# A change to a kernel

A Trainium2 kernel in raw Bass for eight cores. Each change is traced through the code before it is run; then its result is given, and at the end why.

## The inputs

From the reference program:

~~~python
kernel_name = 'mk_decoder_preln_d1_seqx_r8_67efe1'
~~~

The reference program's inputs, by name, type and shape, before any split over the cores:

~~~text
x: float32 [8, 256, 128]
ctx_1024: float32 [8, 256, 128]
mask_SxS2_ff0: float32 [256, 256]
L0_attn_qk_w: float32 [128, 256]
L0_attn_qk_b: float32 [256]
L0_attn_v_w: float32 [128, 128]
L0_attn_cproj_w: float32 [128, 128]
L0_attn_resid_gain: float32 [1, 16, 1, 1]
L0_attn_skip_gain: float32 [1, 16, 1, 1]
L0_attn_centre_gain: float32 [1, 16, 1, 1]
L0_xattn_qkv_base_w: float32 [384, 384]
L0_xattn_qkv_spline_w: float32 [384, 384, 8]
L0_xattn_qkv_scaler: float32 [384, 384]
L0_xattn_out_base_w: float32 [128, 128]
L0_xattn_out_spline_w: float32 [128, 128, 8]
L0_xattn_out_scaler: float32 [128, 128]
L0_ffn_w_gate: int32 [384, 128]
L0_ffn_w_up: int32 [384, 128]
L0_ffn_w_down: int32 [128, 384]
~~~

## The kernel

This version passes the check below. Parts that the changes do not touch are left out, as marked.

~~~python
from contextlib import ExitStack
import numpy as np
import concourse.bass as bass
from concourse import mybir
from concourse.alu_op_type import AluOpType as ALU
ACT = mybir.ActivationFunctionType
F32 = mybir.dt.float32
F32R = mybir.dt.float32r
BF16 = mybir.dt.bfloat16
I32 = mybir.dt.int32
AX = mybir.AxisListType
CORES, S, D, H = 8, 256, 128, 16
P = 128
NT = S // P
HD = D // H
HL = 4
HG = H // HL
ROWS = P // HL
NB = 8
KP = NB + 1
# ... lines 21 to 24 left out
H_GRID = 0.4
# ... lines 26 to 65 left out
class Event:
    def __init__(self, sem, per=1, unit=1):
        self.sem, self.per, self.unit = sem, per, unit
    def at(self, t, n=None):
        return (t * self.per + (self.per if n is None else n)) * self.unit
def build(nc, a, out):
    with ExitStack() as ctx:
        def sb(name, shape, dt=F32):
            return ctx.enter_context(nc.sbuf_tensor(name, shape, dt))
        def sem(name):
            return ctx.enter_context(nc.semaphore(name))
        def event(name, per=1, unit=1):
            return Event(sem(name), per, unit)
        def await_(eng, ev, t, n=None):
            eng.wait_ge(ev.sem, ev.at(t, n))
        banks = [ctx.enter_context(nc.psum_tensor(f"bank{n}", [P, 512], F32)) for n in range(8)]
# ... lines 82 to 117 left out
        ld_spl = [[sem(f"ld_spl{r}_{k}") for k in range(4)] for r in range(3)]
# ... lines 119 to 128 left out
        def warm_up(pe, n, bank, start=True):
            for _ in range(n):
                nc.tensor.matmul(bank[:], idle_in[:, 0:P], idle_in[:], start=start, stop=True, skip_group_check=True)
        class Norm:
            def __init__(self, name, bank_of):
                self.bank_of = bank_of
                self.v = [sb(f"{name}_v{t}", [P, 15]) for t in range(NT)]
                self.xn = [sb(f"{name}_xn{t}", [P, D]) for t in range(NT)]
                self.xt = sb(f"{name}_xt", [P, NT, P])
                self.step = [sem(f"{name}_step{t}") for t in range(NT)]
                self.normed = event(name + "_normed")
                self.turned = event(name + "_turned")
                self.out = event(name + "_out")
            def dve_step(self, dve, t, n):
                v = self.v[t]
                stats, mean_var, mean, var = v[:, 0:6], v[:, 6:8], v[:, 6:7], v[:, 7:8]
                v_eps, r0, w, cubic, r1, prod, r2 = (v[:, c:c + 1] for c in range(8, 15))
                if n:
                    dve.wait_ge(self.step[t], n)
                if n == 0:
                    nc.vector.bn_stats(stats, x[:, t]).then_inc(self.step[t], 1)
                elif n == 1:
                    nc.vector.bn_aggr(mean_var, stats).then_inc(self.step[t], 1)
                elif n == 2:
                    nc.vector.tensor_scalar(v_eps, var, EPS, None, ALU.add).then_inc(self.step[t], 1)
                elif n == 3:
                    nc.vector.tensor_scalar(r0.bitcast(I32), v_eps.bitcast(I32), -0.5, RSQRT_MAGIC, ALU.mult, ALU.add).then_inc(self.step[t], 1)
                elif n == 4:
                    nc.vector.tensor_scalar(w, r0, v_eps, r0, ALU.mult, ALU.mult).then_inc(self.step[t], 1)
                elif n == 5:
                    nc.vector.tensor_scalar(cubic, w, 10.0 / 3.0, w, ALU.subtract, ALU.mult).then_inc(self.step[t], 1)
                elif n == 6:
                    nc.vector.tensor_scalar(r1, cubic, 5.0, r0, ALU.add, ALU.mult).then_inc(self.step[t], 1)
                elif n == 7:
                    nc.vector.tensor_scalar(prod, r1, v_eps, r1, ALU.mult, ALU.mult).then_inc(self.step[t], 1)
                elif n == 8:
                    nc.vector.tensor_scalar(r2, prod, 3.0 / CUBIC**2, r1, ALU.subtract, ALU.mult).then_inc(self.step[t], 1)
                else:
                    nc.vector.tensor_scalar(self.xn[t][:], x[:, t], mean, r2, ALU.subtract, ALU.mult).then_inc(self.normed.sem, 1)
            def dve_steps(self, dve, t, steps):
                for n in steps:
                    self.dve_step(dve, t, n)
# ... lines 171 to 185 left out
        class Attention:
            def __init__(self, name, units, sign, score_banks, turn_banks, values_bank, out_banks, flip_places, act_outs, values_free):
# ... lines 188 to 202 left out
                self.e_done = sem(name + "_e_done")
# ... lines 204 to 213 left out
            def heads_upto(self, u):
                return sum(len(ls) for _, _, ls, _ in self.units[:u])
# ... lines 216 to 232 left out
            def pe_scores_free(self, pe, units):
                t, g, ls, nk = self.units[units[-1]]
                before = units[-1] - len(self.score_banks)
                if before >= 0:
                    pe.wait_ge(self.e_done, self.heads_upto(before + 1))
                self.pe_wait_q(pe, t, ls)
                await_(pe, self.k_ready, nk - 1)
            def act_exp(self, act, u):
                t, g, ls, nk = self.units[u]
                width = nk * P
                if u >= len(probs):
                    await_(act, self.t_ready, u - len(probs))
                for n, l in enumerate(ls):
                    h = g * HL + l
                    self.act_wait_max(act, u, n)
                    at = slice(n * width, (n + 1) * width)
                    nc.scalar.activation(probs[u % len(probs)][:, at], self.score_bank(u)[:, at], ACT.Exp,
                                         bias=self.row_max[t][:, h:h + 1], scale=self.sign).then_inc(self.e_done, 1)
            def pe_turn(self, pe, u):
                t, g, ls, nk = self.units[u]
                before = u - len(self.turn_banks)
                if before >= 0:
                    self.wait_out(pe, before)
                o = self.turn_bank(u)
                for n in range(len(ls)):
                    pe.wait_ge(self.e_done, self.heads_upto(u) + n + 1)
                    for kt in range(nk):
                        c = (kt * len(ls) + n) * P
                        last = nc.tensor.transpose(o[:, c:c + P], probs[u % len(probs)][:, (n * nk + kt) * P:(n * nk + kt + 1) * P], ident)
                last.then_inc(self.t_ready.sem, 1)
# ... lines 263 to 270 left out
            def dve_out(self, dve, u):
                dst, src = self.out_parts(u)
                self.wait_keys_free(dve, u)
                await_(dve, self.t_ready, u)
                nc.vector.tensor_copy(dst, src).then_inc(self.out_by_dve, 1)
# ... lines 276 to 286 left out
            def pe_values(self, pe, t, g):
                for u, unit in enumerate(self.units):
                    if unit[0:2] == (t, g):
                        self.wait_out(pe, u)
                        nk = unit[3]
                if g == 0:
                    await_(pe, self.v_ready, nk - 1)
                    if t:
                        pe.wait_ge(*self.values_free)
                elif g == HG // 2:
                    await_(pe, self.pv_out, t, 1)
                for kt in range(nk):
                    for l in range(HL):
                        last = nc.tensor.matmul(self.values_bank[l * ROWS:(l + 1) * ROWS, g * P:(g + 1) * P],
                                                self.v_aug[:, kt, g * HL + l, :], self.keys_of(t, g)[:, kt, l, :],
                                                start=(kt == 0), stop=(kt == nk - 1), tile_position=(0, l * ROWS), skip_group_check=True)
                last.then_inc(self.pv.sem, 1)
            def act_values(self, act, t, half):
                groups = slice(half * 2, half * 2 + 2)
                await_(act, self.pv, t, half * 2 + 2)
                nc.scalar.activation(o_group[t][:, groups].rearrange("p g q -> p (g q)"), self.values_bank[:, half * 2 * P:(half + 1) * 2 * P],
                                     ACT.Copy).then_inc(self.pv_out.sem, 1)
# ... lines 309 to 315 left out
            def dve_divide(self, dve, t):
                await_(dve, self.o_turned, t)
                o = self.out_banks[t][:].rearrange("p (h r) -> p h r", h=H)
                nc.vector.reciprocal(rsum[t][:], o[:, :, HD]).then_inc(self.o_rsum.sem, 1)
                await_(dve, self.o_rsum, t)
                nc.vector.tensor_tensor(o_tok[t][:].rearrange("p (h d) -> p h d", h=H), o[:, :, 0:HD],
                                        rsum[t][:].unsqueeze(2).broadcast_to([P, H, HD]), ALU.mult).then_inc(self.o_norm.sem, 1)
# ... lines 323 to 326 left out
            def act_flip_out(self, act, t):
                bank, c = self.flip_places[t]
                await_(act, self.flipped, t)
                nc.scalar.activation(self.o_feat[:, t], bank[:, c:c + P], ACT.Copy).then_inc(self.flipped_out.sem, 1)
        q_by_dve, q_by_act = sem("q_by_dve"), sem("q_by_act")
        class SelfAttention(Attention):
# ... lines 333 to 335 left out
            def pe_masks(self, pe, *units):
                pe.wait_ge(ld["masks"], 16)
                for u in units:
                    t, g, ls, nk = self.units[u]
# ... lines 340 to 342 left out
            def pe_scores(self, pe, *units):
                self.pe_scores_free(pe, units)
                if units[0] >= len(self.score_banks):
                    self.pe_masks(pe, *units)
                self.pe_products(units, False)
            def dve_max(self, dve, u):
                t, g, ls, nk = self.units[u]
# ... lines 350 to 355 left out
        class CrossAttention(Attention):
            def pe_wait_q(self, pe, t, ls):
                await_(pe, self.q_ready, t, ls[-1] + 1)
            def pe_scores(self, pe, *units):
                self.pe_scores_free(pe, units)
                self.pe_products(units, True)
            def dve_max(self, dve, u):
                t, g, ls, nk = self.units[u]
                await_(dve, self.s_ready, u)
                o = self.score_bank(u)[:].rearrange("p (n k) -> p n k", n=len(ls))
                for n, l in enumerate(ls):
                    h = g * HL + l
                    nc.vector.tensor_tensor_reduce(o[:, n, :], o[:, n, :], mask_q[:, t], -1.0, -LEAST, ALU.add, ALU.min,
                                                   self.row_max[t][:, h:h + 1]).then_inc(self.s_max, 1)
# ... lines 370 to 376 stand in the diff
                self.u, self.far, self.near = temps or [[sb(f"{name}_{n}{t}", [P, 4, P]) for t in range(NT)] for n in ("u", "far", "near")]
                self.planes = planes or [sb(f"{name}_planes{t}", [P, KP, P]) for t in range(NT)]
                self.folded = event(name + "_folded", groups)
                self.distance = event(name + "_distance", groups)
                self.clipped = event(name + "_clipped", 2 * groups)
                self.squared = event(name + "_squared", 2)
                self.cubed = event(name + "_cubed", 4)
                self.basis = event(name + "_basis", 2)
# ... lines 385 to 390 stand in the diff
                return slice(n * self.per, (n + 1) * self.per)
            def act_tanh(self, act, t):
                act.wait_ge(*self.ready_in(t))
                nc.scalar.activation(self.planes[t][:, NB], self.source(t), ACT.Tanh, scale=0.5).then_inc(self.tanh_out.sem, 1)
            def act_fold(self, act, t, n):
                act.wait_ge(*self.ready_in(t))
                for k in range(4)[self.at(n)]:
                    last = nc.scalar.activation(self.u[t][:, k], self.source(t), ACT.Abs, bias=col(f"fold{k}"), scale=1.0 / H_GRID)
                last.then_inc(self.folded.sem, 1)
            def act_distance(self, act, t, n):
                u = self.u[t][:, self.at(n)]
                await_(act, self.folded, t, n + 1)
                nc.scalar.activation(u, u, ACT.Abs, bias=col("minus2")).then_inc(self.distance.sem, 1)
            def act_clip(self, act, t, n):
                u = self.u[t][:, self.at(n)]
                await_(act, self.distance, t, n + 1)
                for buf, reach in ((self.far, "plus2"), (self.near, "plus1")):
                    nc.scalar.activation(buf[t][:, self.at(n)], u, ACT.Relu, bias=col(reach), scale=-1.0).then_inc(self.clipped.sem, 1)
# ... lines 409 to 415 stand in the diff
            def pool_silu(self, pool, t):
                await_(pool, self.tanh_out, t)
                gated = self.planes[t][:, NB]
# ... lines 419 to 424 stand in the diff
                await_(dve, self.squared, t, i + 1)
                nc.vector.scalar_tensor_tensor(out=far, in0=far2, scalar=1.0 / 6.0, in1=far, op0=ALU.mult, op1=ALU.mult).then_inc(self.cubed.sem, 1)
                nc.vector.scalar_tensor_tensor(out=near2, in0=near2, scalar=4.0 / 6.0, in1=near, op0=ALU.mult, op1=ALU.mult).then_inc(self.cubed.sem, 1)
# ... lines 428 to 435 stand in the diff
                for n, k in enumerate(range(4)[self.part(i)]):
                    for plane, side in ((k, ALU.is_lt), (k + 4, ALU.is_ge)):
                        nc.vector.scalar_tensor_tensor(out=self.planes[t][:, plane], in0=self.source(t), scalar=H_GRID * (k - 1.5),
                                                       in1=basis[:, n], op0=side, op1=ALU.mult).then_inc(self.masked.sem, 1)
            def pe_wait(self, pe, t, n):
                if self.order[n] == NB:
                    await_(pe, self.silu, t)
                else:
                    await_(pe, self.masked, t, n + 1 - (n > self.order.index(NB)))
        x2_added = event("x2_added")
        norm1 = Norm("norm1", [banks[7], banks[5]])
        norm2 = Norm("norm2", [banks[6], banks[4]])
        norm3 = Norm("norm3", [banks[5], banks[6]])
        all_lanes, lane_pairs = tuple(range(HL)), [(0, 1), (2, 3)]
        def by_lanes(t):
            return [(t, g, ls, NT) for ls in lane_pairs for g in range(HG)]
        self_att = SelfAttention("self", [(0, g, all_lanes, 1) for g in range(HG)] + by_lanes(1),
                                 1.0, [*banks[0:3], banks[6]], banks[3:5], banks[5], [banks[5], banks[3]], [(banks[5], 0), (banks[5], 0)],
                                 (6, 10), (x2_added.sem, 1))
        cross = CrossAttention("cross", by_lanes(0) + by_lanes(1),
                               -1.0, [banks[5], banks[0], *banks[6:8], banks[1]], banks[3:5], banks[2], [banks[2], banks[0]],
                               [(banks[2], 0), (banks[0], 0)], (2, 3, 6, 7, 10, 11, 14), None)
        cross.values_free = (cross.flipped_out.sem, 1)
# ... lines 459 to 470 stand in the diff
        k_projected = sem("k_projected")
        v_done = sem("v_done")
        centre_out = sem("centre_out")
        extra = event("extra")
        extra_out = event("extra_out")
        self_proj = event("self_proj")
        q_bank, k_bank = [banks[3], banks[5]], banks[4]
        v_bank = banks[7][:].rearrange("p (t n d) -> p t n d", t=NT, n=2)
        extra_bank = banks[7]
        proj_place = [banks[5][:, P:2 * P]] * NT
# ... lines 481 to 488 left out
        kan_bank = [banks[0], banks[1]]
        rot_bank = [[banks[5], banks[3]], [banks[4], banks[7]]]
        kan_v = [banks[2][:, t * P:(t + 1) * P] for t in range(NT)]
# ... lines 492 to 494 left out
        out_place = [banks[6][:, 0:P], banks[3][:, 0:P]]
# ... lines 496 to 504 left out
        gate_bank, up_bank, down_bank = [banks[4], banks[2]], [banks[1], banks[0]], [banks[7], banks[3]]
        with nc.Block() as block:
            @block.sync
            def _(sp):
# ... lines 509 to 537 left out
            def _(pool):
# ... lines 539 to 544 left out
                nc.gpsimd.tensor_scalar(lane_bias[:], scaled_lanes, bias_q, None, ALU.mult).then_inc(lane_bias_set, 1)
                pool.wait_ge(ld["attn"], 16)
                for n, dst in ((0, wv2[:, 0]), (1, wv2[:, 1]), (2, wv_skip[:])):
                    nc.gpsimd.tensor_tensor(dst.rearrange("p (h d) -> p h d", d=HD), vw.rearrange("p (h d) -> p h d", d=HD),
                                            gains[:, n, :].unsqueeze(2).broadcast_to([P, H, HD]), ALU.mult).then_inc(small_w, 1)
                def scale(r, c, dst, done):
                    pool.wait_ge(ld_spl[r][c % 4], 16)
                    nc.gpsimd.tensor_tensor(dst, spl[:, r, c], scaler[:, r], ALU.mult).then_inc(done, 1)
                pool.wait_ge(ld["scaler"], 16)
                for i, c in enumerate(PLANE_ORDER):
# ... lines 555 to 558 left out
                    nc.gpsimd.tensor_tensor(kan_w(1, c), kan_w(1, c), spl[:, 2, c], ALU.add).then_inc(kan_w_ready[1], 1)
                    if i == 3:
                        pool.wait_ge(ld["base"], 16)
                        nc.gpsimd.tensor_tensor(base[:, 1], base[:, 1], base[:, 2], ALU.add).then_inc(base_summed, 1)
                        pool.wait_ge(base_summed, 1)
                        nc.gpsimd.tensor_scalar(kan_w(1, NB), base[:, 1], 0.5, None, ALU.mult).then_inc(kan_w_ready[1], 1)
                pool.wait_ge(ld["scaler_x"], 16)
                for c in STEPS:
                    if c == NB:
                        nc.gpsimd.tensor_scalar(kan_w(0, NB), base[:, 0], 0.5, None, ALU.mult).then_inc(kan_w_ready[0], 1)
# ... lines 569 to 571 left out
                nc.gpsimd.tensor_scalar(kan_wo[:, NB], out_w[:, NB], 0.5, None, ALU.mult).then_inc(out_w_ready, 1)
                for c in range(2):
                    nc.gpsimd.tensor_tensor(kan_wo[:, c], out_w[:, c], out_w[:, KP], ALU.mult).then_inc(out_w_ready, 1)
# ... lines 575 to 580 left out
                for l in range(HL):
                    nc.gpsimd.tensor_scalar(cross.q[:, l, 1], q_roped[:, 1], col(f"lane{l}"), None, ALU.mult).then_inc(cross.q_ready.sem, 1)
                for c in range(2, NB):
                    nc.gpsimd.tensor_tensor(kan_wo[:, c], out_w[:, c], out_w[:, KP], ALU.mult).then_inc(out_w_ready, 1)
                pool.wait_ge(ld["ffn"], 16)
                nc.gpsimd.tensor_scalar(ffn_w[:], ffn_i[:], float(np.float32(1.0 / 127.0)), None, ALU.mult).then_inc(ffn_ready, 1)
# ... lines 587 to 589 left out
            def _(act):
# ... lines 591 to 638 left out
                for u in range(4, 6):
                    self_att.act_exp(act, u)
                self_att.act_values(act, 0, 0)
                self_att.act_exp(act, 6)
                self_att.act_values(act, 0, 1)
                self_att.act_exp(act, 7)
                ctx_kan.act_square(act, 0, 0)
                ctx_kan.act_fold(act, 1, 0)
                self_att.act_out(act, 6)
                self_att.act_exp(act, 8)
                self_att.act_flip_out(act, 0)
                ctx_kan.act_distance(act, 1, 0)
                for u in range(9, 11):
                    self_att.act_exp(act, u)
                act.wait_ge(ctx_kan.masked.sem, 4)
                ctx_kan.act_square(act, 0, 1)
                self_att.act_exp(act, 11)
                self_att.act_values(act, 1, 0)
                self_att.act_out(act, 10)
                ctx_kan.act_clip(act, 1, 0)
                self_att.act_values(act, 1, 1)
                act.wait_ge(ctx_kan.masked.sem, NB)
                ctx_kan.act_square(act, 1, 0)
                norm2.act(act, 0)
                x_kan.act_fold(act, 0, 0)
                self_att.act_flip_out(act, 1)
                x_kan.act_distance(act, 0, 0)
                x_kan.act_clip(act, 0, 0)
                act.wait_ge(ctx_kan.masked.sem, NB + 4)
                ctx_kan.act_square(act, 1, 1)
                act.wait_ge(self_att.e_done, self_att.heads_upto(len(self_att.units)))
                await_(act, norm2.out, 0)
                x_kan.act_square(act, 0, 0)
                norm2.act(act, 1)
                x_kan.act_fold(act, 0, 1)
                x_kan.act_distance(act, 0, 1)
                x_kan.act_clip(act, 0, 1)
                act.wait_ge(ctx_kan.masked.sem, 2 * NB)
                x_kan.act_square(act, 0, 1)
                ctx_kan.act_tanh(act, 0)
                ctx_kan.act_tanh(act, 1)
                x_kan.act_tanh(act, 0)
                for n in range(2):
                    x_kan.act_fold(act, 1, n)
                    x_kan.act_distance(act, 1, n)
                    x_kan.act_clip(act, 1, n)
                    act.wait_ge(x_kan.masked.sem, 4 * (n + 1))
                    x_kan.act_square(act, 1, n)
# ... lines 687 to 706 stand in the diff
                cross.act_out(act, 10)
                cross.act_exp(act, 13)
                cross.act_out(act, 11)
# ... lines 710 to 735 stand in the diff
                    gate(t)
            @block.tensor
            def _(pe):
                def project():
                    pe.wait_ge(ld["qk_w"], 16)
                    await_(pe, norm1.out, NT - 1)
                    xt = norm1.xt[:].rearrange("p t q -> p (t q)")
                    nc.tensor.matmul(k_bank[:, 0:S], qk_w[:, P:2 * P], xt, start=True, stop=True).then_inc(k_projected, 1)
                    for bank in q_bank:
                        nc.tensor.matmul(bank[:, 0:S], qk_w[:, 0:P], xt, start=True, stop=True).then_inc(q_projected, 1)
# ... lines 746 to 762 left out
                def project_out(t):
                    await_(pe, self_att.flipped_out, t)
                    nc.tensor.matmul(proj_place[t], extra_t[:, t], w_proj, start=True, stop=False)
                    nc.tensor.matmul(proj_place[t], self_att.o_feat[:, t], w_proj, start=False, stop=True).then_inc(self_proj.sem, 1)
                def kan_qk(source, w, t, steps):
                    o = kan_bank[t]
                    for i in steps:
                        c = STEPS[i]
                        source.pe_wait(pe, t, i)
                        pe.wait_ge(kan_w_ready[w], i + 1)
                        for n in range(2):
                            last = nc.tensor.matmul(o[:, n * P:(n + 1) * P], kan_w(w, c)[:, n * D:(n + 1) * D], source.planes[t][:, c],
                                                    start=(source is ctx_kan and i == n == 0), stop=False, skip_group_check=True)
                    if source is x_kan and i == NB:
                        last.then_inc(kan_done.sem, 1)
                def kan_values(source, w, t, steps):
                    for i in steps:
                        c = STEPS[i]
                        source.pe_wait(pe, t, i)
                        pe.wait_ge(kan_w_ready[w], i + 1)
                        last = nc.tensor.matmul(kan_v[t], source.planes[t][:, c], kan_w(w, c)[:, 2 * D:3 * D],
                                                start=(source is ctx_kan and i == t == 0), stop=False, skip_group_check=True)
                    if source is x_kan and i == NB:
                        last.then_inc(kan_v_done.sem, 1)
                def rotate(t, s):
                    pe.wait_ge(ld["rope"], 16)
                    await_(pe, sin_done, t, 2 - s)
                    nc.tensor.matmul(rot_bank[t][s][:, 0:P], rope_rot, qk_sin[:, t, s * P:(s + 1) * P],
                                     start=True, stop=True).then_inc(rotated.sem, 1)
                def output(t, steps):
                    pe.wait_ge(out_w_ready, NB + 1)
                    for i in steps:
                        c = STEPS[i]
                        out_kan.pe_wait(pe, t, i)
                        last = nc.tensor.matmul(out_place[t], out_kan.planes[t][:, c], kan_wo[:, c, :],
                                                start=(i == 0), stop=(i == KP - 1), skip_group_check=True)
                        if i == KP - 1:
                            last.then_inc(out_done.sem, 1)
                def widen(n, t):
                    pe.wait_ge(ffn_ready, 1)
                    await_(pe, norm3.out, t)
                    bank, done = ((gate_bank[t], gate_done), (up_bank[t], up_done))[n]
                    for f in range(FT):
                        last = nc.tensor.matmul(bank[:, f * P:(f + 1) * P], ffn_w[:, n, f * P:(f + 1) * P], norm3.xt[:, t],
                                                start=True, stop=True)
                    last.then_inc(done.sem, 1)
                def down(t):
                    await_(pe, h_done, t)
                    for f in range(FT):
                        last = nc.tensor.matmul(down_bank[t][:, 0:D], h[t][:, f, :], ffn_w[:, 2, f * P:(f + 1) * P],
                                                start=(f == 0), stop=(f == FT - 1))
                    last.then_inc(down_done.sem, 1)
# ... lines 815 to 832 left out
                for g in range(2):
                    self_att.pe_values(pe, 0, g)
                self_att.pe_turn(pe, 4)
                for g in range(2, 4):
                    self_att.pe_values(pe, 0, g)
                for u in range(5, 7):
                    self_att.pe_turn(pe, u)
                self_att.pe_scores(pe, 8, 9, 10, 11)
                self_att.pe_turn_out(pe, 0)
                self_att.pe_turn(pe, 7)
                self_att.pe_flip(pe, 0)
                self_att.pe_turn(pe, 8)
                project_out(0)
                self_att.pe_turn(pe, 9)
                self_att.pe_values(pe, 1, 0)
                self_att.pe_turn(pe, 10)
                self_att.pe_values(pe, 1, 1)
                self_att.pe_turn(pe, 11)
                warm_up(pe, 2, banks[2])
                for g in (2, 3):
                    self_att.pe_values(pe, 1, g)
# ... lines 854 to 862 left out
                kan_values(ctx_kan, 1, 0, range(0, 4))
                norm2.pe(pe, 1)
                kan_qk(ctx_kan, 1, 1, range(5, 9))
                kan_values(ctx_kan, 1, 0, range(5, 9))
                kan_qk(x_kan, 0, 0, range(0, 4))
                kan_values(ctx_kan, 1, 1, range(0, 4))
                kan_qk(ctx_kan, 1, 0, [4])
                kan_values(ctx_kan, 1, 0, [4])
                kan_qk(ctx_kan, 1, 1, [4])
                kan_qk(x_kan, 0, 0, range(4, 9))
                kan_values(ctx_kan, 1, 1, range(4, 5))
                kan_qk(x_kan, 0, 1, range(0, 5))
                for s in (1, 0):
                    rotate(0, s)
                kan_values(ctx_kan, 1, 1, range(5, 7))
                kan_qk(x_kan, 0, 1, range(5, 9))
                kan_values(ctx_kan, 1, 1, range(7, 9))
                rotate(1, 1)
# ... lines 881 to 897 stand in the diff
                cross.pe_values(pe, 0, 1)
                cross.pe_turn(pe, 7)
                cross.pe_turn(pe, 8)
                cross.pe_values(pe, 0, 2)
                cross.pe_turn(pe, 9)
                cross.pe_values(pe, 0, 3)
                cross.pe_scores(pe, 12, 13, 14, 15)
# ... lines 905 to 941 stand in the diff
                    dve.wait_ge(q_projected, 1)
                    for l in range(HL // 2):
                        nc.vector.tensor_scalar(self_att.q[:, l].rearrange("p t q -> p (t q)"), q_bank[0][:, 0:S], bias_q, col(f"scaled_lane{l}"),
                                                ALU.add, ALU.mult).then_inc(q_by_dve, 1)
                def centre():
                    await_(dve, self_att.v_ready, NT - 1)
                    nc.vector.tensor_copy(v_centre[:], v_bank[:, :, 1]).then_inc(centre_out, 1)
                def residual(t, done, place, added):
                    await_(dve, done, t)
                    nc.vector.tensor_tensor(x[:, t], x[:, t], place, ALU.add).then_inc(added.sem, 1)
                    await_(dve, added, t)
                def rope_sides(t, s):
                    at = slice(s * P, (s + 1) * P)
                    dve.wait_ge(ld["rope"], 16)
                    await_(dve, kan_done, t)
                    nc.vector.tensor_tensor(qk_sin[:, t, at], kan_bank[t][:, at], sin[:, t, at], ALU.mult).then_inc(sin_done.sem, 1)
                    nc.vector.tensor_tensor(qk_cos[:, t, at], kan_bank[t][:, at], cos[:, t, at], ALU.mult).then_inc(cos_done.sem, 1)
                def rope_sum(t, s, dst, done):
                    await_(dve, rotated, t, 2 - s)
                    await_(dve, cos_done, t, 2 - s)
                    nc.vector.tensor_tensor(dst, rot_bank[t][s][:, 0:P], qk_cos[:, t, s * P:(s + 1) * P], ALU.add).then_inc(done.sem, 1)
                def gated(t):
                    await_(dve, silu_done, t)
                    await_(dve, up_done, t)
                    nc.vector.tensor_tensor(h[t].rearrange("p f q -> p (f q)"), h[t].rearrange("p f q -> p (f q)"), up_bank[t][:, 0:FT * P],
                                            ALU.mult).then_inc(h_done.sem, 1)
# ... lines 968 to 973 left out
                self_att.dve_out(dve, 0)
                centre()
                self_att.dve_out(dve, 1)
                self_att.dve_out(dve, 2)
                self_att.dve_max(dve, 4)
                self_att.dve_out(dve, 3)
                for u in range(5, 8):
                    self_att.dve_max(dve, u)
                self_att.dve_out(dve, 4)
                self_att.dve_out(dve, 5)
# ... lines 984 to 986 left out
                self_att.dve_divide(dve, 0)
# ... lines 988 to 994 left out
                self_att.dve_out(dve, 8)
                norm2.dve_steps(dve, 0, range(2, 4))
                ctx_kan.dve_cubes(dve, 0, 1)
                norm2.dve_steps(dve, 0, range(4, 6))
                self_att.dve_out(dve, 9)
                norm2.dve_steps(dve, 0, range(6, 8))
                ctx_kan.dve_basis(dve, 0, 1)
                norm2.dve_steps(dve, 0, range(8, 10))
                ctx_kan.dve_planes(dve, 0, 1)
                self_att.dve_out(dve, 11)
                ctx_kan.dve_cubes(dve, 1, 0)
                ctx_kan.dve_basis(dve, 1, 0)
                self_att.dve_divide(dve, 1)
                ctx_kan.dve_planes(dve, 1, 0)
                residual(1, self_proj, proj_place[1], x2_added)
                norm2.dve_steps(dve, 1, range(0, 3))
                ctx_kan.dve_cubes(dve, 1, 1)
                norm2.dve_steps(dve, 1, range(3, 6))
                ctx_kan.dve_basis(dve, 1, 1)
                norm2.dve_steps(dve, 1, range(6, 10))
                ctx_kan.dve_planes(dve, 1, 1)
                for i in range(2):
                    x_kan.dve_cubes(dve, 0, i)
                    x_kan.dve_basis(dve, 0, i)
                    x_kan.dve_planes(dve, 0, i)
                x_kan.dve_cubes(dve, 1, 0)
                x_kan.dve_basis(dve, 1, 0)
                x_kan.dve_planes(dve, 1, 0)
                for s in (1, 0):
                    rope_sides(0, s)
                x_kan.dve_cubes(dve, 1, 1)
                x_kan.dve_basis(dve, 1, 1)
                x_kan.dve_planes(dve, 1, 1)
# ... lines 1028 to 1032 left out
                dve.wait_ge(ld["mask_q"], 16)
                cross.dve_max(dve, 0)
                rope_sum(1, 0, q_roped[:, 1], roped)
                for u in range(1, 4):
                    cross.dve_max(dve, u)
                for first_unit in (0, 4, 8):
                    cross.dve_out(dve, first_unit)
                    cross.dve_out(dve, first_unit + 1)
                    cross.dve_max(dve, first_unit + 4)
                    if first_unit == 8:
# ... lines 1043 to 1069 stand in the diff
                    residual(t, down_done, down_bank[t][:, 0:D], y_added)
def laid_out(inputs, core):
    i = {n: np.asarray(v) for n, v in inputs.items()}
    def heads(w):
        return w.reshape(H, 3, HD, *w.shape[1:]).swapaxes(0, 1).reshape(w.shape)
    def tiles(m):
        return m.reshape(NT, P, -1).transpose(1, 0, 2).reshape(P, -1)
    def pieces(w):
        w = np.moveaxis(w, 0, -1)
        return np.moveaxis(w.reshape(-1, P, *w.shape[1:]), 0, 1)
# ... lines 1080 to 1109 left out
~~~

## The check

Each version is built for the chip and then run in the instruction-level simulator with its race detector on. The run must end, and the outputs must be finite and agree with the reference within bounds. A version can fail by a data race, a semaphore race, a deadlock, NaN or inf, wrong values, a read of memory that it has not written, or a refusal by the build. The simulator fills memory that was never written with NaN and refuses most reads of bytes that still belong to an earlier tile.

## Change 1, to the kernel above

~~~diff
--- before.py
+++ after.py
@@ -370,7 +370,7 @@
             def act_wait_max(self, act, u, n):
                 act.wait_ge(self.s_max, self.heads_upto(u + 1))
         class Splines:
-            def __init__(self, name, source, ready, groups, squares, temps=None, planes=None):
+            def __init__(self, name, source, ready, groups, squares, temps=None, planes=None, by_dve=()):
                 self.source, self.ready_in = source, ready
                 self.groups, self.per = groups, 4 // groups
                 self.squares = squares
@@ -385,6 +385,9 @@
                 self.tanh_out = event(name + "_tanh_out")
                 self.gated = event(name + "_gated")
                 self.silu = event(name + "_silu")
+                self.by_dve = by_dve
+                self.fold_step, self.clipped_by_dve = ([[sem(f"{name}_{n}{t}{i}") if (t, i) in by_dve else None for i in range(2)] for t in range(NT)]
+                                                       for n in ("fold_step", "clipped_by_dve"))
                 self.masked = event(name + "_masked", NB)
                 self.order = STEPS
             def at(self, n):
@@ -409,7 +412,10 @@
             def part(self, i):
                 return slice(2 * i, 2 * i + 2)
             def act_square(self, act, t, i):
-                await_(act, self.clipped, t, 2 * (i * self.groups // 2 + 1))
+                if (t, i) in self.by_dve:
+                    act.wait_ge(self.clipped_by_dve[t][i], 2)
+                else:
+                    await_(act, self.clipped, t, 2 * (i * self.groups // 2 + 1))
                 for buf, square in zip((self.far, self.near), self.squares(t, i)):
                     last = nc.scalar.activation(square, buf[t][:, self.part(i)], ACT.Square)
                 last.then_inc(self.squared.sem, 1)
@@ -419,6 +425,22 @@
                 nc.gpsimd.tensor_tensor(gated, gated, self.source(t), ALU.mult).then_inc(self.gated.sem, 1)
                 await_(pool, self.gated, t)
                 nc.gpsimd.tensor_tensor(gated, gated, self.source(t), ALU.add).then_inc(self.silu.sem, 1)
+            def dve_clip(self, dve, t, i):
+                at = self.part(i)
+                u, far, near = (buf[t][:, at] for buf in (self.u, self.far, self.near))
+                step = self.fold_step[t][i]
+                dve.wait_ge(*self.ready_in(t))
+                for k in range(4)[at]:
+                    nc.vector.tensor_scalar(self.u[t][:, k], self.source(t), 1.0 / H_GRID, 1.5 - k, ALU.mult, ALU.add).then_inc(step, 1)
+                dve.wait_ge(step, 2)
+                nc.vector.scalar_tensor_tensor(out=u, in0=u, scalar=-1.0, in1=u, op0=ALU.mult, op1=ALU.max).then_inc(step, 1)
+                dve.wait_ge(step, 3)
+                nc.vector.tensor_scalar(u, u, 2.0, None, ALU.subtract).then_inc(step, 1)
+                dve.wait_ge(step, 4)
+                nc.vector.scalar_tensor_tensor(out=u, in0=u, scalar=-1.0, in1=u, op0=ALU.mult, op1=ALU.max).then_inc(step, 1)
+                dve.wait_ge(step, 5)
+                nc.vector.tensor_scalar(near, u, 1.0, 0.0, ALU.subtract, ALU.min).then_inc(self.clipped_by_dve[t][i], 1)
+                nc.vector.tensor_scalar(far, u, 2.0, 0.0, ALU.subtract, ALU.min).then_inc(self.clipped_by_dve[t][i], 1)
             def dve_cubes(self, dve, t, i):
                 far, near = self.far[t][:, self.part(i)], self.near[t][:, self.part(i)]
                 far2, near2 = self.squares(t, i)
@@ -428,8 +450,9 @@
             def dve_basis(self, dve, t, i):
                 far = self.far[t][:, self.part(i)]
                 basis, cube = self.squares(t, i)
+                wide, narrow = (cube, far) if (t, i) in self.by_dve else (far, cube)
                 await_(dve, self.cubed, t, 2 * i + 2)
-                nc.vector.tensor_tensor(basis, far, cube, ALU.subtract).then_inc(self.basis.sem, 1)
+                nc.vector.tensor_tensor(basis, wide, narrow, ALU.subtract).then_inc(self.basis.sem, 1)
             def dve_planes(self, dve, t, i):
                 basis, _ = self.squares(t, i)
                 await_(dve, self.basis, t, i + 1)
@@ -459,12 +482,10 @@
         def beside(*parts):
             halves = [bank[:].rearrange("p (n k q) -> p n k q", n=2, k=2) for bank in parts]
             return lambda t, i: (halves[i][:, 0], halves[i][:, 1])
-        def in_planes(planes):
-            return lambda t, i: (planes[t][:, 2 * i:2 * i + 2], planes[t][:, 4 + 2 * i:6 + 2 * i])
         ctx_kan = Splines("ctx_kan", lambda t: ctx_t[:, t * P:(t + 1) * P], lambda t: (ld["ctx"], 16), 1, beside(banks[7], banks[7]))
         x_kan = Splines("x_kan", lambda t: norm2.xt[:, t], lambda t: (norm2.out.sem, t + 1), 2, beside(banks[6], banks[7]))
-        out_kan = Splines("out_kan", lambda t: cross.o_feat[:, t], lambda t: (cross.flipped_out.sem, t + 1), 2, in_planes(x_kan.planes),
-                          temps=(ctx_kan.u, ctx_kan.far, ctx_kan.near), planes=ctx_kan.planes)
+        out_kan = Splines("out_kan", lambda t: cross.o_feat[:, t], lambda t: (cross.flipped_out.sem, t + 1), 2, beside(banks[5], banks[1]),
+                          temps=(ctx_kan.u, ctx_kan.far, ctx_kan.near), planes=ctx_kan.planes, by_dve=((0, 0), (0, 1), (1, 1)))
         v_centre = sb("v_centre", [P, NT, D])
         extra_t = sb("extra_t", [P, NT, P])
         q_projected = sem("q_projected")
@@ -687,20 +708,20 @@
                     if n == 0:
                         x_kan.act_tanh(act, 1)
                 q_copies(0)
-                for u in range(4):
+                for u in range(5):
                     cross.act_exp(act, u)
                 cross.act_out(act, 2)
-                cross.act_exp(act, 4)
+                cross.act_exp(act, 5)
                 cross.act_out(act, 3)
-                cross.act_exp(act, 5)
+                cross.act_exp(act, 6)
                 v_to_sbuf()
-                for u in range(6, 8):
-                    cross.act_exp(act, u)
+                cross.act_exp(act, 7)
+                cross.act_exp(act, 8)
                 cross.act_out(act, 6)
-                cross.act_exp(act, 8)
+                cross.act_exp(act, 9)
                 cross.act_values(act, 0, 0)
                 cross.act_out(act, 7)
-                for u in range(9, 12):
+                for u in range(10, 12):
                     cross.act_exp(act, u)
                 cross.act_values(act, 0, 1)
                 cross.act_exp(act, 12)
@@ -710,26 +731,21 @@
                 cross.act_exp(act, 14)
                 cross.act_flip_out(act, 0)
                 cross.act_exp(act, 15)
-                out_kan.act_fold(act, 0, 0)
-                out_kan.act_distance(act, 0, 0)
                 cross.act_out(act, 14)
-                out_kan.act_clip(act, 0, 0)
-                cross.act_values(act, 1, 0)
-                out_kan.act_square(act, 0, 0)
-                cross.act_values(act, 1, 1)
-                out_kan.act_fold(act, 0, 1)
-                out_kan.act_distance(act, 0, 1)
-                out_kan.act_clip(act, 0, 1)
+                out_kan.act_tanh(act, 0)
+                act.wait_ge(cross.e_done, cross.heads_upto(len(cross.units)))
+                for i in range(2):
+                    out_kan.act_square(act, 0, i)
+                    cross.act_values(act, 1, i)
                 cross.act_flip_out(act, 1)
-                out_kan.act_square(act, 0, 1)
-                out_kan.act_tanh(act, 0)
-                for n in range(2):
-                    out_kan.act_fold(act, 1, n)
-                    out_kan.act_distance(act, 1, n)
-                    out_kan.act_clip(act, 1, n)
-                    out_kan.act_square(act, 1, n)
-                    if n == 0:
-                        out_kan.act_tanh(act, 1)
+                out_kan.act_fold(act, 1, 0)
+                out_kan.act_distance(act, 1, 0)
+                out_kan.act_clip(act, 1, 0)
+                act.wait_ge(out_kan.masked.sem, 4)
+                out_kan.act_square(act, 1, 0)
+                out_kan.act_tanh(act, 1)
+                act.wait_ge(out_kan.masked.sem, NB)
+                out_kan.act_square(act, 1, 1)
                 bring_silu()
                 for t in range(NT):
                     norm3.act(act, t)
@@ -881,17 +897,19 @@
                 pe.wait_ge(ld["mask_q"], 16)
                 await_(pe, cos_done, NT - 1)
                 cross.pe_scores(pe, 0, 1, 2, 3)
+                rotate(1, 0)
                 kan_values(x_kan, 0, 0, range(0, 6))
-                rotate(1, 0)
+                cross.pe_turn(pe, 0)
                 kan_values(x_kan, 0, 0, range(6, 9))
                 await_(pe, roped, NT - 1)
-                cross.pe_turn(pe, 0)
-                kan_values(x_kan, 0, 1, range(0, 3))
                 cross.pe_turn(pe, 1)
                 cross.pe_scores(pe, 4, 5, 6, 7)
-                kan_values(x_kan, 0, 1, range(3, 9))
-                for u in range(2, 6):
-                    cross.pe_turn(pe, u)
+                cross.pe_turn(pe, 2)
+                cross.pe_turn(pe, 3)
+                kan_values(x_kan, 0, 1, range(0, 5))
+                cross.pe_turn(pe, 4)
+                kan_values(x_kan, 0, 1, range(5, 9))
+                cross.pe_turn(pe, 5)
                 cross.pe_scores(pe, 8, 9, 10, 11)
                 cross.pe_values(pe, 0, 0)
                 cross.pe_turn(pe, 6)
@@ -905,37 +923,30 @@
                 cross.pe_turn_out(pe, 0)
                 cross.pe_turn(pe, 10)
                 cross.pe_turn(pe, 11)
-                cross.pe_turn(pe, 12)
                 cross.pe_flip(pe, 0)
-                cross.pe_turn(pe, 13)
-                cross.pe_turn(pe, 14)
-                cross.pe_values(pe, 1, 0)
-                cross.pe_values(pe, 1, 1)
-                cross.pe_turn(pe, 15)
-                cross.pe_values(pe, 1, 2)
-                cross.pe_values(pe, 1, 3)
+                for u in range(12, 16):
+                    cross.pe_turn(pe, u)
+                for g in range(HG):
+                    cross.pe_values(pe, 1, g)
                 cross.pe_turn_out(pe, 1)
-                warm_up(pe, 2, banks[7])
-                output(0, range(0, 3))
+                output(0, range(0, 2))
                 cross.pe_flip(pe, 1)
-                output(0, range(3, 4))
-                warm_up(pe, 2, banks[7])
+                output(0, range(2, 4))
                 for i in range(4, KP):
+                    warm_up(pe, 1, banks[7])
                     output(0, range(i, i + 1))
+                for i in range(KP):
                     warm_up(pe, 1, banks[7])
-                for i in range(KP):
                     output(1, range(i, i + 1))
-                    if i < KP - 2:
-                        warm_up(pe, 1, banks[7])
+                warm_up(pe, 4, banks[7])
                 norm3.pe(pe, 0)
-                for n in range(2):
-                    widen(n, 0)
-                down(0)
-                warm_up(pe, 6, banks[6])
+                widen(0, 0)
                 norm3.pe(pe, 1)
+                widen(1, 0)
                 for n in range(2):
                     widen(n, 1)
-                down(1)
+                for t in range(NT):
+                    down(t)
             @block.vector
             def _(dve):
                 def self_q_copies():
@@ -1043,27 +1054,32 @@
                         cross.dve_divide(dve, 0)
                     for u in range(first_unit + 5, first_unit + 8):
                         cross.dve_max(dve, u)
-                for u in (12, 13, 15):
-                    cross.dve_out(dve, u)
+                cross.dve_out(dve, 12)
+                cross.dve_out(dve, 13)
+                out_kan.dve_clip(dve, 0, 0)
+                cross.dve_out(dve, 15)
+                out_kan.dve_clip(dve, 0, 1)
                 out_kan.dve_cubes(dve, 0, 0)
                 out_kan.dve_basis(dve, 0, 0)
+                cross.dve_divide(dve, 1)
                 out_kan.dve_planes(dve, 0, 0)
-                cross.dve_divide(dve, 1)
                 out_kan.dve_cubes(dve, 0, 1)
                 out_kan.dve_basis(dve, 0, 1)
                 out_kan.dve_planes(dve, 0, 1)
+                out_kan.dve_clip(dve, 1, 1)
                 out_kan.dve_cubes(dve, 1, 0)
                 out_kan.dve_basis(dve, 1, 0)
                 out_kan.dve_planes(dve, 1, 0)
                 residual(0, out_done, out_place[0], x3_added)
-                norm3.dve_steps(dve, 0, range(0, 3))
                 out_kan.dve_cubes(dve, 1, 1)
-                norm3.dve_steps(dve, 0, range(3, 6))
                 out_kan.dve_basis(dve, 1, 1)
-                norm3.dve_steps(dve, 0, range(6, 10))
                 out_kan.dve_planes(dve, 1, 1)
+                norm3.dve_steps(dve, 0, range(0, 4))
                 residual(1, out_done, out_place[1], x3_added)
-                norm3.dve_steps(dve, 1, range(10))
+                for n in range(10):
+                    norm3.dve_step(dve, 1, n)
+                    if n + 4 < 10:
+                        norm3.dve_step(dve, 0, n + 4)
                 for t in range(NT):
                     gated(t)
                 for t in range(NT):
~~~

### Trace

1. The diff in order:
 - `Splines.__init__` gains `by_dve=()`, plus the grids `fold_step` and `clipped_by_dve`, with semaphores only at listed (t, i).
 - `act_square` waits on `clipped_by_dve[t][i]` at 2 for listed pairs, otherwise on `clipped`.
 - New `dve_clip` writes `u`, `near` and `far` on VectorE.
 - `dve_basis` swaps its subtraction for listed pairs.
 - `in_planes` goes. `out_kan` squares go to banks 5 and 1, with `by_dve=((0, 0), (0, 1), (1, 1))`.
 - ACT: the cross exp/out order shifts by one. The tail drops most `out_kan` fold/distance/clip calls and keeps only (1, 0).
 - PE: `rotate(1, 0)`, the turns, value matmuls, warm-ups, and the norm3/widen/down calls move.
 - DVE: three `dve_clip` calls are added and norm3 steps are interleaved.

2. Signs in `dve_clip`. For k=0 the fold gives x/0.4 + 1.5. |.| comes from max(-u, u), then 2 is subtracted, then |.| again. `near` = min(u-1, 0) and `far` = min(u-2, 0), the negatives of relu(1-u) and relu(2-u). Squares are unchanged and cubes change sign, so the basis must be near-cube minus far-cube. `wide, narrow = (cube, far)` gives that, since `near2` holds the near cube. The arithmetic holds.

3. Step counts in `dve_clip`. Two folds (k = 0, 1 or 2, 3) bring `fold_step` to 2. The three later in-place operations raise it to 3, 4 and 5, and each is preceded by a wait for the prior value. `near` and `far` raise `clipped_by_dve` to 2, which `act_square` requires. Each (t, i) has its own semaphore. All of these operands are in SBUF, start at partition 0 and are float32. This closes.

4. Who writes banks 5 and 1 near the squares? `cross` uses bank 5 for score units 0, 5, 10, 15 and bank 1 for 4, 9, 14. Before the squares, ACT waits `cross.e_done` at `heads_upto(16)` = 32, so every exp has completed. Each exp follows its scores and `dve_max`. Later PE work visible here writes bank 7 for warm-ups, bank 2 for values, and banks 6 and 3 for `output`. `up_bank[0]` is bank 1, but `widen(1, 0)` follows `norm3.out` and so comes after the out_kan bases and planes. No overlap shows.

5. Does `pe_turn(0)`, now before `await_(pe, roped, NT - 1)`, overwrite a rotation? It writes bank 3, which is `rot_bank[0][1]`. The preceding `pe_scores` awaits `k_ready` for nk-1 = 1. The rope_sum lines that would raise it for side 1 are left out, apart from the visible q-side sum for t=1. `rot_bank[1][0]` is bank 4, first overwritten by `pe_turn(1)`, still behind the `roped` wait. The printed lines show no break.

6. Could the early cross order stall? `exp(4)` precedes `act_out(2)`. Unit 4 scores follow PE turn(1), and their free wait is `heads_upto(3)` from 7-5=2. They therefore need only exp 0..2. `dve_max(4)` follows `dve_out(0)` and `dve_out(1)`, which need turns 0 and 1. Turn(4) needs out(2), which follows exp(4), and exp(4) does not need turn(4). In the middle, `exp(8)` precedes `act_out(6)`. Scores 8..11 come after turn(5), which needs out(3), already issued after exp(5). No cycle.

7. The end of cross. `dve_clip(0, 0)` waits for `flipped_out` at 1, raised by `act_flip_out(0)` after exp(14). PE issues flip(0) before turns 12..15. Turn(14) needs out(12) and turn(15) needs out(13), both before the clip on DVE. ACT does `act_out(14)`, then tanh(0), then square(0, 0) on `clipped_by_dve[0][0]` ≥ 2. `pe_values(1, 2)` needs `pv_out` from `act_values(1, 0)`, which needs groups 0 and 1 only. This runs on to `act_flip_out(1)`.

8. Now the ACT path for (1, 0). `out_kan` has groups=2, so `self.folded = event(name + "_folded", groups)` has per=2, distance per=2 and clipped per=4. `Event.at` returns `(t * self.per + n) * unit`.
 - `out_kan.act_fold(act, 1, 0)` issues k=0, 1, and the last increments `folded` by 1.
 - `out_kan.act_distance(act, 1, 0)` runs `await_(act, self.folded, t, n + 1)`, that is at(1, 1) = 1*2+1 = 3.
 Who supplies the other two? Previously `act_fold(act, 0, 0)` and `act_fold(act, 0, 1)` did, and both lines are deleted.

9. Test whether another increment exists. `dve_clip` increments only `fold_step` and `clipped_by_dve`. `ctx_kan` and `x_kan` have semaphores under their own names, and `temps=` shares buffers, not events. Every visible out_kan call in the ACT tail is in the diff. The left-out early ACT lines precede cross attention, where a fold of `cross.o_feat` would itself need `flipped_out`. So `folded` reaches 1 and the wait asks for 3.

10. The same gap repeats behind it. `act_clip(1, 0)` needs distance at 3 with one increment available. `act_square(1, 0)`, not in `by_dve`, needs clipped at 1*4+2 = 6 with two available. ACT would stop at the first of these. Its queue is strict FIFO by the Trainium skill's PSUM page, so nothing later on it runs.

11. Consequence on the others. DVE reaches `dve_cubes(1, 0)` and waits for `squared` at 1*2+1 = 3, which only ACT supplies. It has 2. PE gets through `output(0, ...)` and then waits for t=1 planes from `masked`. All three stop. The `masked` waits ACT would meet later (4, NB) are fed by t=0 planes, but are never reached.

12. Forecast: six new semaphores are few beside 256, though the total cannot be formed. No race was found before the stall. The wait for `folded` ≥ 3 with one increment is unmet on every schedule, so the run is expected to hang on ACT at `out_kan.act_distance(act, 1, 0)`.

Verdict before the run: it deadlocks (chance of passing: 3 in 100).

### Result

The version deadlocked.

~~~text
DeadlockException: Deadlock detected!
simulate(): machine quiescent with 24 timeline(s) still parked — deadlock:
  core 0 I-1403: parked on SemWait { wait: SyncWait { sync_type: semaphore, id: 221, ant_name: Some("out_kan_masked"), wait_mode: sem_ge_imm, wait_value: Some(9), wait_reg: None }, receive_overhead_ns: 29 }
  core 0 I-1866: parked on SemWait { wait: SyncWait { sync_type: semaphore, id: 209, ant_name: Some("out_kan_squared"), wait_mode: sem_ge_imm, wait_value: Some(3), wait_reg: None }, receive_overhead_ns: 7 }
[cut]
~~~

## Trying a fix

Step 8 found it. `out_kan_squared` ≥ 3 is `dve_cubes(1, 0)` waiting behind ACT's `folded` ≥ 3; `out_kan_masked` ≥ 9 is PE's first t=1 plane. ACT's own entry is likely in the cut part. Step 10's `distance` and `clipped` counts need the same cure.

~~~diff
--- before.py
+++ after.py
@@ -403,11 +403,13 @@
             def act_distance(self, act, t, n):
                 u = self.u[t][:, self.at(n)]
-                await_(act, self.folded, t, n + 1)
+                act.wait_ge(self.folded.sem, self.act_groups_before(t, n) + 1)
                 nc.scalar.activation(u, u, ACT.Abs, bias=col("minus2")).then_inc(self.distance.sem, 1)
             def act_clip(self, act, t, n):
                 u = self.u[t][:, self.at(n)]
-                await_(act, self.distance, t, n + 1)
+                act.wait_ge(self.distance.sem, self.act_groups_before(t, n) + 1)
                 for buf, reach in ((self.far, "plus2"), (self.near, "plus1")):
                     nc.scalar.activation(buf[t][:, self.at(n)], u, ACT.Relu, bias=col(reach), scale=-1.0).then_inc(self.clipped.sem, 1)
+            def act_groups_before(self, t, n):
+                return t * self.groups + n - sum(pair < (t, n) for pair in self.by_dve)
             def part(self, i):
                 return slice(2 * i, 2 * i + 2)
@@ -416,5 +418,5 @@
                     act.wait_ge(self.clipped_by_dve[t][i], 2)
                 else:
-                    await_(act, self.clipped, t, 2 * (i * self.groups // 2 + 1))
+                    act.wait_ge(self.clipped.sem, 2 * (self.act_groups_before(t, i * self.groups // 2) + 1))
                 for buf, square in zip((self.far, self.near), self.squares(t, i)):
                     last = nc.scalar.activation(square, buf[t][:, self.part(i)], ACT.Square)
~~~

For (1, 0) the helper gives 2 + 0 - 2 = 0, so the waits become 1, 1 and 2, exactly what ACT supplies. With empty `by_dve` all counts stay as before. ACT's `masked` waits at 4 and 8 precede reuse of banks 5 and 1, and all four squares raise `squared`. The remaining risk is a race in the reordered cross attention or a left-out line that the stall hid; the visible order shows none. Chance of passing: 86 in 100.

The patched version passed the check.

The pass confirms that the three lowered targets let ACT go on and that no second fault lay behind the stall in the simulator; the patched version was not run on a chip. The patch cures the fault and gives up neither an overlap nor a part of the change. The `distance` and `clipped` edits were not tested alone. The helper compares (t, i) with (t, n), so a listed pair fits it only with `groups=2`, as in `out_kan`.

## Why change 1 failed

The deciding rule comes from the code: `Event.at` gives an absolute target, which holds only while every earlier group raises the same semaphore. Before the change ACT issued both t=0 groups itself, so the totals were met. A chip would hang too, since the Trainium skill's page on debugging hangs names unsatisfiable semaphore waits as a cause.

The trace in hindsight. The forecast before the first run was right, and steps 8 to 11 hold: they decided it, and the message agrees with step 11.

Step 4's list of later PE writes is incomplete. It omits `cross.pe_turn_out(pe, 1)` and `cross.pe_flip(pe, 1)`, whose places are in bank 0, and the gate and down banks, none of which holds the squares. `norm3` is built with `[banks[5], banks[6]]`, so `norm3.pe(pe, 0)` likely writes bank 5, where the (1, 0) squares lie. DVE issues the `norm3` steps after the last `out_kan.dve_planes`, so the conclusion is not upset.

Step 5 rested on left-out rope lines. Step 9 ruled out earlier folds partly by inference over left-out ACT lines. Step 3's float32 for the source rests on the unprinted declaration of `o_feat`. The patched version keeps the new square banks and the `dve_clip` arithmetic, so its pass settles the doubts in steps 2 to 7 for the simulator. That is no evidence about the chip.

To carry over. When some iterations of a step move to another engine with their own semaphores, recompute every remaining wait on the old cumulative semaphore, because `t * per + n` still counts the increments that moved away.
